# A change to a kernel

A Trainium2 kernel in Tile for eight cores. Each change is traced through the code before it is run; then its result is given, and at the end why.

## The inputs

From the reference program:

~~~python
kernel_name = 'mk_early_fusion_d1_tok_img1024_r4_4a9458'
~~~

The reference program's inputs, by name, type and shape, before any split over the cores:

~~~text
x: bfloat16 [64, 3, 64, 64]
txt: bfloat16 [64, 128, 256]
L0_tok_W: bfloat16 [256, 768]
L0_tok_b: bfloat16 [256]
L0_tok_pos_emb: bfloat16 [16, 256]
L0_attn_qkv_w: bfloat16 [768, 256]
L0_attn_qkv_b: bfloat16 [768]
L0_attn_fc_w: bfloat16 [256, 256]
L0_attn_fc_b: bfloat16 [256]
L0_ffn_w_ln1: bfloat16 [256]
L0_ffn_Wq: bfloat16 [256, 1024]
L0_ffn_Wkva: bfloat16 [256, 64]
L0_ffn_Wkvb: bfloat16 [32, 512]
L0_ffn_Wo: bfloat16 [1024, 256]
L0_ffn_w_ln2: bfloat16 [256]
L0_ffn_Wgate: bfloat16 [256, 8]
L0_ffn_expert_bias: bfloat16 [8]
L0_ffn_Wg: bfloat16 [8, 256, 128]
L0_ffn_Wu: bfloat16 [8, 256, 128]
L0_ffn_Wd: bfloat16 [8, 128, 256]
L0_ffn_sWg: bfloat16 [1, 256, 128]
L0_ffn_sWu: bfloat16 [1, 256, 128]
L0_ffn_sWd: bfloat16 [1, 128, 256]
~~~

## The kernel

This version passes the check below. Parts that the changes do not touch are left out, as marked.

~~~python
import numpy as np
from concourse import mybir
F32 = mybir.dt.float32
F16 = mybir.dt.float16
BF16 = mybir.dt.bfloat16
ALU = mybir.AluOpType
ACT = mybir.ActivationFunctionType
AX = mybir.AxisListType
NB = 8
T = 144
N = NB * T
NT = 9
EPS = 1e-5
GB = 2
NG = NB // GB
W = GB * T
NEG = -60000.0
def input_shard_spec():
    c = ("core_a", "core_b", "hbm")
    return {"x": (c, None, None, None), "txt": (c, None, None)}
def _consts():
    p = np.arange(128)
    parts16, off16, o = [], {}, 0
    def add(name, a):
        nonlocal o
        a = np.asarray(a, np.float32).reshape(128, -1)
        off16[name] = (o, a.shape[1])
        parts16.append(a)
        o += a.shape[1]
    add("ident", np.eye(128))
    e2 = np.zeros((128, 4, 128))
    for j in range(4):
        for t in range(4):
            e2[32 * j + 4 * t + j, t, :] = 1
    add("e2", e2)
    eimg = np.zeros((128, 2, 128))
    sel = np.zeros((128, 2, 128))
    for g in range(2):
        for c in range(128):
            eimg[g * 8 + c // 16, g, c] = 1
            for r in range(4):
                sel[c, g, 32 * r + g * 8 + c // 16] = 1
    e2c = e2.copy()
    for j in range(4):
        for c in (1, 2, 3):
            e2c[32 * j + 15 + c, :, 32 * c : 32 * c + 32] = 1
    add("e2c", e2c)
    add("m4c", np.stack([np.where(p < 32 * c, NEG, 0) for c in (1, 2, 3)], 1))
    b3 = np.zeros((128, 128))
    r3 = np.zeros((128, T))
    for j in range(4):
        for c in (1, 2, 3):
# ... lines 53 to 89 left out
def kernel(tc, ins, outs):
# ... lines 91 to 95 left out
    mm = nc.tensor.matmul
    V, S, G = nc.vector, nc.scalar, nc.gpsimd
    with (
        tc.sbuf_pool(name="const", bufs=1) as cp,
        tc.sbuf_pool(name="big", bufs=1) as bp,
        tc.sbuf_pool(name="work", bufs=2) as wp,
        tc.sbuf_pool(name="ppool", bufs=4) as ppool,
        tc.sbuf_pool(name="gp", bufs=2) as gp,
        tc.psum_pool(name="ps", bufs=2) as ps,
    ):
        S.preload_act_table_set("natural_log_exp_and_others")
        def dma(eng, o_, i_):
            eng.dma_start(out=o_, in_=i_)
        early = bp.tile([128, 8192], BF16, name="early", tag="early")
# ... lines 110 to 112 left out
        c32 = cp.tile([128, c32np.shape[1]], F32, name="c32")
        c16 = cp.tile([128, c16np.shape[1]], F16, name="c16")
        hb = bp.tile([128, NB, 256], BF16, name="hb", tag="hb")
        stg = bp.tile([128, 6144], BF16, name="stg", tag="STG")
# ... lines 117 to 119 left out
        rows = cp.tile([128, 1800], BF16, name="rows")
        pose = cp.tile([128, 256], BF16, name="pose")
# ... lines 122 to 135 left out
        RO = {}
# ... lines 137 to 144 left out
        wkva = cp.tile([128, 2, 64], BF16, name="wkva")
        dma(nc.sync, wkva[:], ins["L0_ffn_Wkva"].rearrange("(a p) d -> p a d", p=128))
        wkvb = cp.tile([64, 512], BF16, name="wkvb")
        for r in range(2):
            dma(nc.sync, wkvb[32 * r : 32 * r + 32, :], ins["L0_ffn_Wkvb"][:, :])
        wo = cp.tile([128, 4, 256], BF16, name="wo")
# ... lines 151 to 153 left out
        wgate = cp.tile([128, 2, 8], BF16, name="wgate")
        dma(nc.sync, wgate[:], ins["L0_ffn_Wgate"].rearrange("(a p) d -> p a d", p=128))
        wg = cp.tile([128, 9, 2, 128], BF16, name="wg")
        wu = cp.tile([128, 9, 2, 128], BF16, name="wu")
        wd = cp.tile([128, 9, 256], BF16, name="wd")
# ... lines 159 to 164 left out
        def C(name):
            o, w = off16[name]
            return c16[:, o : o + w]
        ident32 = c32[:, 0:128]
        cosT, sinT = c32[:, 128:272], c32[:, 272:416]
        mlo = c32[:, 416:417]
        ident16 = C("ident")
        bm8 = C("bm8").rearrange("p (h d) -> p h d", d=32)
        bm8g = bm8.unsqueeze(1)
        identb = cp.tile([128, 128], BF16, name="identb")
        V.tensor_copy(out=identb[:], in_=ident32)
        def pmm(shape=None, dt=F32):
            return ps.tile(shape or [128, 512], dt, name="pm", tag="mm")
        def evac(eng, o_, i_):
            if eng == "s":
                S.copy(out=o_, in_=i_)
            else:
                V.tensor_copy(out=o_, in_=i_)
        for k in range(6):
            (V if k % 2 else G).tensor_copy(
                out=xs2[:, k],
                in_=xs[:, k // 2, (k % 2) * 512 : (k % 2) * 512 + 512].rearrange("q (p n w) -> q n p w", p=8, n=4),
            )
        PT = bp.tile([128, 6, 32, 4], BF16, name="PT")
        tokT = bp.tile([128, 6, 256], BF16, name="tokT", tag="tokT")
# ... lines 190 to 193 left out
        for k in range(6):
            evac("v" if k % 2 else "s", PT[:, k].rearrange("p m n -> p n m"), pt[:, k])
        for half in range(2):
            pt = pmm([128, 3, 256], BF16)
            for k in range(3):
                for a in range(2):
                    kk = half * 3 + k
                    nc.tensor.transpose(out=pt[:, k, a * 128 : a * 128 + 128], in_=tokw[:, a, kk * 128 : kk * 128 + 128], identity=identb[:])
            evac("s" if half else "v", tokT[:, half * 3 : half * 3 + 3], pt[:])
        pimg = pmm([128, 256])
        mm(out=pimg[:], lhsT=C("selpos"), rhs=pose[:], start=True, stop=False)
        mm(out=pimg[:], lhsT=C("r0"), rhs=RO["L0_tok_b"], start=False, stop=False)
        for k in range(6):
            mm(out=pimg[:], lhsT=PT[:, k].rearrange("p m n -> p (m n)"), rhs=tokT[:, k, :], start=False, stop=(k == 5))
        h = bp.tile([128, NT, 256], F32, name="h")
        evac("v", h[:, 0], pimg[:])
        wQ = cp.tile([128, 2, 16, 2, 16], BF16, name="wQ")
        wK = cp.tile([128, 2, 16, 2, 16], BF16, name="wK")
        wV = cp.tile([128, 2, 16, 16], BF16, name="wV")
# ... lines 213 to 221 left out
        bQK = cp.tile([128, 2, 16, 2, 16], BF16, name="bQK")
        bV = cp.tile([128, 16, 16], BF16, name="bV")
# ... lines 224 to 236 left out
        cols = cp.tile([128, 16], F32, name="cols")
        evac("v", cols[:, 0:12], pcol[:, 0:12])
        V.tensor_scalar(out=cols[:, 12:16], in0=cols[:, 4:8], scalar1=mlo, scalar2=None, op0=ALU.mult)
        stat = bp.tile([128, NT, 6], F32, name="stat")
        mv1 = bp.tile([128, NT, 2], F32, name="mv1")
        rs1 = bp.tile([128, NT], F32, name="rs1")
        mvg = bp.tile([128, 2, NG, 3, 2], F32, name="mvg")
        V.memset(mvg[:], 1.0)
        xn = bp.tile([128, NT, 256], F32, name="xn")
        xTh = bp.tile([128, 2, N], F16, name="xTh")
        xTl = bp.tile([128, 2, N], F16, name="xTl")
        xrT = xTh
        xmT = xTl[:].rearrange("p k (g n) -> p k g n", g=NG)
        OT = bp.tile([128, 4, N], F16, name="OT")
        nh6 = cp.tile([128, 6], F32, name="nh6")
        V.memset(nh6[:], -0.5)
        def stats(o_, src, q, i):
            V.bn_stats(out=stat[q, i], in_=src)
            V.bn_aggr(out=o_, in_=stat[q, i])
        def ln1_stats(*idx):
            for i in idx:
                stats(mv1[:, i], h[:, 0] if i == 0 else hb[:, i - 1], slice(0, 128), i)
            n_ = len(idx)
            sl = slice(idx[0], idx[0] + n_)
            tv = wp.tile([128, 3], F32, name="tv", tag="tv")
            V.tensor_scalar(out=tv[:, 0:n_], in0=mv1[:, sl, 1], scalar1=EPS, scalar2=None, op0=ALU.add)
            G.tensor_tensor(out=rs1[:, sl], in0=tv[:, 0:n_], in1=nh6[:, 0:n_], op=ALU.pow)
        def ln1_apply(*idx):
            for i in idx:
                src = h[:, 0] if i == 0 else hb[:, i - 1]
                V.tensor_scalar(out=xn[:, i], in0=src, scalar1=mv1[:, i, 0:1], scalar2=rs1[:, i : i + 1], op0=ALU.subtract, op1=ALU.mult)
        def ln1_T(*idx):
# ... lines 269 to 274 left out
            for k in range(2):
                if idx == (0,):
                    hi, lo = (x_[:, k, :, 0:16] for x_ in xv)
                    src = pt[:, k, 0].rearrange("p (b n) -> p b n", n=16)
                else:
                    hi, lo = (x_[:, k, idx[0] - 1 : idx[0] + 1, 16:T] for x_ in xv)
                    src = pt[:, k]
                S.copy(out=hi, in_=src)
                V.tensor_tensor(out=lo, in0=src, in1=hi, op=ALU.subtract)
            for i in idx:
                src = h[:, 0] if i == 0 else hb[:, i - 1]
                G.tensor_tensor(out=h[:, i], in0=src, in1=xn[:, i], op=ALU.add)
        def ln1(g):
            idx = (1 + 2 * g, 2 + 2 * g)
            ln1_stats(*idx)
            yield
            ln1_apply(*idx)
            yield
            ln1_T(*idx)
            yield
        OTi = {}
        def image_cols(key, g):
            oi = gp.tile([128, 4, GB, 16], F16, name="OTi", tag="OTi", bufs=2)
            G.tensor_copy(out=oi[:], in_=OT[:, :, g * W : g * W + W].rearrange("p t (b n) -> p t b n", n=T)[:, :, :, 0:16])
            OTi[key] = oi
        def pieces(g):
            for bi in range(GB):
                yield bi, slice(0, 128), 1 + GB * g + bi
            yield 2, slice(32 * g, 32 * g + 32), 0
        def outproj(g, key, w_, bias, dst, prev, z):
            pf = pmm([128, 2, 256])
            for bi in range(GB):
                c0 = (GB * g + bi) * T + 16
                for t in range(4):
                    mm(out=pf[:, bi], lhsT=OT[:, t, c0 : c0 + 128], rhs=w_[:, t], start=(t == 0), stop=(t == 3 and bias is None))
                if bias is not None:
                    mm(out=pf[:, bi], lhsT=C("r0"), rhs=bias, start=False, stop=True)
            ti = slice(1 + GB * g, 1 + GB * g + GB)
# ... lines 313 to 315 left out
            for t in range(4):
                mm(out=pi[q], lhsT=OTi[key][:, t].rearrange("p b n -> p (b n)"), rhs=w_[:, t], start=(t == 0), stop=(t == 3 and bias is None))
            if bias is not None:
                mm(out=pi[q], lhsT=C("r0")[:, 0:32], rhs=bias, start=False, stop=True)
            V.tensor_tensor(out=dst[q, 0], in0=pi[q], in1=prev[q, 0], op=ALU.add)
            for s_, q_, i in pieces(g):
                stats(mvg[q_, z, g, s_], dst[q_, i], q_, i)
        def fc(g):
            outproj(g, (1, g), fcT, RO["L0_attn_fc_b"], h, h, 0)
            yield
            tv = wp.tile([128, 2, 3], F32, name="tv2", tag="tv2")
# ... lines 327 to 329 left out
            rg = wp.tile([128, 2, 3], F32, name="rg", tag="rg")
            G.tensor_tensor(out=rg[:].rearrange("p a b -> p (a b)"), in0=tv[:].rearrange("p a b -> p (a b)"), in1=nh6[:], op=ALU.pow)
            yield
            xr = wp.tile([128, 3, 256], F32, name="xr", tag="xr")
# ... lines 334 to 348 left out
        lg = bp.tile([128, NG, 3, 8], F32, name="lg")
        V.memset(lg[:], 0.0)
        comb = cp.tile([128, NG, 3, 128], F16, name="comb")
        combT = bp.tile([128, N], F16, name="combT", tag="tokT")
        obi = bp.tile([128, 256], BF16, name="obi")
        def wo_gate(g):
            outproj(g, (2, g), wo, None, xn, xn, 1)
            yield
            tv = wp.tile([128, 3], F32, name="tv", tag="tv")
            mu, v_ = mvg[:, 1, g, :, 0], mvg[:, 1, g, :, 1]
            V.tensor_tensor(out=tv[:], in0=mu, in1=mu, op=ALU.mult)
            V.scalar_tensor_tensor(out=tv[:], in0=tv[:], scalar=EPS, in1=v_, op0=ALU.add, op1=ALU.add)
            rg = wp.tile([128, 3], F32, name="rg1", tag="rg1")
            G.tensor_tensor(out=rg[:], in0=tv[:], in1=nh6[:, 0:3], op=ALU.pow)
            yield
            xm = wp.tile([128, 3, 256], F32, name="xm", tag="xr")
            for s_, q, i in pieces(g):
                V.tensor_scalar(out=xm[q, s_], in0=xn[q, i], scalar1=rg[q, s_ : s_ + 1], scalar2=None, op0=ALU.mult)
            for s_, q, i in pieces(g):
                G.tensor_tensor(out=h[q, i], in0=h[q, i], in1=xn[q, i], op=ALU.add)
            yield
            q = slice(32 * g, 32 * g + 32)
            for k in range(2):
                kc = slice(k * 128, k * 128 + 128)
                pt = pmm([128, W])
                for bi in range(GB):
                    nc.tensor.transpose(out=pt[:, bi * 128 : bi * 128 + 128], in_=xm[:, bi, kc], identity=ident32)
                nc.tensor.transpose(out=pt[:, 256:288], in_=xm[q, 2, kc], identity=ident32[q, q])
                S.activation(out=xmT[:, k, g], in_=pt[:], func=ACT.Copy, bias=0.0, scale=cols[:, 10 + k : 11 + k])
            yield
            pg = pmm([128, 3, 8])
            for s_, q_, i in pieces(g):
                n_ = q_.stop - q_.start
                for k in range(2):
                    mm(out=pg[q_, s_], lhsT=xmT[:, k, g, s_ * 128 : s_ * 128 + n_], rhs=wgate[:, k], start=(k == 0), stop=False)
                mm(out=pg[q_, s_], lhsT=C("r0")[:, 0:n_], rhs=RO["L0_ffn_expert_bias"], start=False, stop=True)
            V.tensor_copy(out=lg[:, g, 0:2], in_=pg[:, 0:2])
            V.tensor_copy(out=lg[q, g, 2], in_=pg[q, 2])
            yield
            l3 = lg[:, g]
            m1 = wp.tile([128, 3], F32, name="m1", tag="m1")
            m2 = wp.tile([128, 3], F32, name="m2", tag="m2")
            eq = wp.tile([128, 3, 8], F32, name="eq", tag="eq")
            l2 = wp.tile([128, 3, 8], F32, name="l2", tag="l2")
            bc = lambda a: a[:].unsqueeze(2).to_broadcast([128, 3, 8])
            V.tensor_reduce(out=m1[:], in_=l3, axis=AX.X, op=ALU.max)
            V.tensor_tensor(out=eq[:], in0=l3, in1=bc(m1), op=ALU.is_ge)
            V.scalar_tensor_tensor(out=l2[:], in0=eq[:], scalar=-1e30, in1=l3, op0=ALU.mult, op1=ALU.add)
            V.tensor_reduce(out=m2[:], in_=l2[:], axis=AX.X, op=ALU.max)
            V.tensor_tensor(out=eq[:], in0=l3, in1=bc(m2), op=ALU.is_ge)
            V.tensor_tensor(out=l2[:], in0=l3, in1=bc(m1), op=ALU.subtract)
            S.activation(out=l2[:], in_=l2[:], func=ACT.Exp)
            yield
            V.tensor_tensor(out=l2[:], in0=l2[:], in1=eq[:], op=ALU.mult)
            V.tensor_reduce(out=m2[:], in_=l2[:], axis=AX.X, op=ALU.add)
            V.reciprocal(out=m2[:], in_=m2[:])
            V.tensor_tensor(out=comb[:, g, :, 0:8], in0=l2[:], in1=bc(m2), op=ALU.mult)
            yield
            yield
            pc = pmm([128, W])
            for bi in range(GB):
                mm(out=pc[:, bi * 128 : bi * 128 + 128], lhsT=comb[:, g, bi], rhs=ident16, start=True, stop=True)
            mm(out=pc[:, 256:288], lhsT=comb[q, g, 2], rhs=ident16[q, q], start=True, stop=True)
            S.copy(out=combT[:, g * W : g * W + W], in_=pc[:])
            yield
        mbuf = []
        def moe(g):
            if not mbuf:
                mbuf.append(bp.tile([128, 2, 9, W], F16, name="hh", tag="STG"))
                mbuf.append(bp.tile([128, 2, 8, 512], BF16, name="every_all", tag="early"))
            hh, ev = (m_[:, g % 2] for m_ in mbuf)
            for e in range(9):
                pg = ps.tile([128, 2, 512], F32, name="pg", tag="S")
                for z, w in enumerate((wg, wu)):
                    for k in range(2):
                        mm(out=pg[:, z, 0:W], lhsT=w[:, e, k], rhs=xmT[:, k, g], start=(k == 0), stop=(k == 1))
                sg = wp.tile([128, W], F16, name="sg", tag="sg", bufs=3)
                S.activation(out=sg[:], in_=pg[:, 0, 0:W], func=ACT.Silu)
                if e < 8:
                    pc = pmm()
                    mm(out=pc[:, 0:W], lhsT=C("e8")[:, e * 128 : e * 128 + 128], rhs=combT[:, g * W : g * W + W], start=True, stop=True)
                    sc = wp.tile([128, W], F16, name="sc", tag="sc", bufs=3)
                    V.tensor_tensor(out=sc[:], in0=pc[:, 0:W], in1=sg[:], op=ALU.mult)
                else:
                    sc = sg
                V.tensor_tensor(out=hh[:, e], in0=pg[:, 1, 0:W], in1=sc[:], op=ALU.mult)
                yield
            py = ps.tile([128, 2, 256], F32, name="py", tag="po", bufs=1)
            pyi = ps.tile([128, 256], F32, name="pyi", tag="pz", bufs=1)
            q = slice(32 * g, 32 * g + 32)
            for bi in range(GB):
                for e in range(9):
                    mm(out=py[:, bi], lhsT=hh[:, e, bi * 128 : bi * 128 + 128], rhs=wd[:, e], start=(e == 0), stop=(e == 8))
            for e in range(9):
                mm(out=pyi[q], lhsT=hh[:, e, 256:288], rhs=wd[:, e], start=(e == 0), stop=(e == 8))
            ob = wp.tile([128, 512], BF16, name="ob", tag="ob", bufs=2)
            V.tensor_tensor(out=ob[:].rearrange("p (b d) -> p b d", b=2), in0=py[:], in1=h[:, 1 + GB * g : 1 + GB * g + GB], op=ALU.add)
            V.tensor_tensor(out=obi[q], in0=pyi[q], in1=h[q, 0], op=ALU.add)
            dst = out.rearrange("(r b) n d -> n r b d", r=8)
            def share(every, mine):
                with tc.collective(replica_groups=[list(range(8))], shared_outs=[every], sems=1) as cc:
                    (recv,) = cc.sems
                    inc = cc.remote_dma_broadcast_einops(every, mine, remote_sem=recv, repeat="R p f -> S p R f")
                    cc.wait_inc(recv, inc, acquire=[every])
            share(ev, ob[:])
            for bi in range(GB):
                (nc.sync, nc.scalar)[bi % 2 if g == NG - 1 else 0].dma_start(out=dst[16:T, :, GB * g + bi, :], in_=ev[:, :, bi * 256 : bi * 256 + 256])
            if g == NG - 1:
                evi = bp.tile([128, 8, 256], BF16, name="evi", tag="hb")
                share(evi[:], obi[:])
                for b in range(NB):
                    (nc.sync, nc.scalar)[b % 2].dma_start(out=dst[0:16, :, b, :], in_=evi[16 * b : 16 * b + 16])
            yield
        M4 = [cp.tile([128, GB, 4, 32], F16, name=f"M4_{i}") for i in range(2)]
        bdb = [cp.tile([128, 3, 4, GB, 4, 16], F16, name=f"bdb{i}") for i in range(3)]
        bdr = [cp.tile([128, 1, GB, 4, 16], F16, name=f"bdr{i}") for i in range(3)]
# ... lines 465 to 471 left out
        def bd(dst, src, nt, nb, eng):
            for j in range(4):
                q = slice(32 * j, 32 * j + 32)
                iv = src[q, 0:nt, 0:W].rearrange("p t (b n) -> p t b n", n=T)[:, :, :, 0:16]
                eng[j % len(eng)].tensor_copy(out=dst[q, 0:nt, :, j, :], in_=iv)
        def block(bi):
            return slice(bi * T, bi * T + T)
        def bn(ap, nb):
            return ap.rearrange("p (b n) -> p b n", b=nb)
        def bcast(ap, p_, n_):
            return ap.unsqueeze(1).to_broadcast([p_, GB, n_])
        nb = GB
        mTs = {}
        def maxima(key, hf, terms, causal):
            mx = wp.tile([128, GB, 8], F32, name="mx", tag="mx")
            mxd = wp.tile([128, GB, 16], F16, name="mxd", tag="mxd")
            def image():
                kn = 16 if causal else T
                si = pmm()
                if causal:
                    mm(out=si[:, 0 : nb * 16], lhsT=ident16, rhs=bcast(C("dSi"), 128, 16), start=True, stop=False, skip_group_check=True)
                for bi in range(nb):
                    for tt in range(2):
                        t = 2 * hf + tt
                        for ti, (Q, Qb, K, Kb, ksh) in enumerate(terms):
                            mm(
                                out=si[64 * tt : 64 * tt + 64, bi * kn : bi * kn + kn],
                                lhsT=Qb[:, t, bi].rearrange("p a c -> p (a c)"),
                                rhs=K[:, 0 if ksh else t, bi * T : bi * T + kn],
                                start=(ti == 0 and not causal),
                                stop=(ti == len(terms) - 1),
                                skip_group_check=True,
                            )
                mxi = wp.tile([128, GB], F32, name="mxi", tag="mxi")
                V.tensor_reduce(out=mxi[:], in_=bn(si[:, 0 : nb * kn], nb), axis=AX.X, op=ALU.max)
                V.scalar_tensor_tensor(
                    out=mxd[:],
                    in0=mxi[:].unsqueeze(2).to_broadcast([128, nb, 16]),
                    scalar=-1.0,
                    in1=bcast(C("msk16"), 128, 16),
                    op0=ALU.mult,
                    op1=ALU.mult,
                )
            for k_ in range(4):
                tt, half = divmod(k_, 2)
                t = 2 * hf + tt
                st = ps.tile([128, 2, 512], F32, name="st", tag="S")
                if causal:
                    for jj in range(2):
                        q = slice(32 * (half * 2 + jj), 32 * (half * 2 + jj) + 32)
                        mm(
                            out=bn(st[:, jj, 0:W], nb)[:, :, 48:T],
                            lhsT=C("b3")[q],
                            rhs=bcast(C("r3")[q, 48:T], 32, T - 48),
                            start=True,
                            stop=False,
                            skip_group_check=True,
                        )
                    for jj in range(2):
                        for r in range(4):
                            q = slice(32 * r, 32 * r + 32)
                            mm(
                                out=bn(st[q, jj, 0:W], nb)[:, :, 16 + 32 * r : 48 + 32 * r],
                                lhsT=ident16[q, q],
                                rhs=bcast(C("dS")[q], 32, 32),
                                start=False,
                                stop=False,
                                skip_group_check=True,
                            )
                for bi in range(nb):
                    for ti, (Q, Qb, K, Kb, ksh) in enumerate(terms):
                        for jj in range(2):
                            q = slice(32 * (half * 2 + jj), 32 * (half * 2 + jj) + 32)
                            mm(
                                out=st[:, jj, block(bi)],
                                lhsT=Q[q, t, bi * T + 16 : bi * T + T],
                                rhs=K[q, 0 if ksh else t, block(bi)],
                                start=(ti == 0 and not causal),
                                stop=(ti == len(terms) - 1),
                                skip_group_check=True,
                            )
                    if bi < nb - 1:
                        yield
                V.tensor_reduce(
                    out=mx[:, :, 2 * k_ : 2 * k_ + 2].rearrange("p b j -> p j b"),
                    in_=st[:, :, 0:W].rearrange("p j (b n) -> p j b n", n=T),
                    axis=AX.X,
                    op=ALU.max,
                )
                if k_ == 2:
                    image()
                yield
            m4 = M4[hf]
            V.tensor_scalar(
                out=m4[:, :, :, 8 * hf : 8 * hf + 8],
                in0=mx[:].unsqueeze(2).to_broadcast([128, nb, 4, 8]),
                scalar1=-1.0,
                scalar2=None,
                op0=ALU.mult,
            )
            yield
            pm = pmm()
            for bi in range(nb):
                mm(out=pm[:, bi * T + 16 : bi * T + T], lhsT=m4[:, bi].rearrange("p a c -> p (a c)"), rhs=ident16, start=True, stop=True)
            mm(out=bn(pm[:, 0:W], nb)[:, :, 0:16], lhsT=C("sel")[:, hf * 128 : hf * 128 + 128], rhs=mxd[:], start=True, stop=True)
            mT = wp.tile([128, W], F16, name="mT", tag="mT")
            S.copy(out=mT[:], in_=pm[:, 0:W])
            mTs[key, hf] = mT
            yield
        def probs(key, hf, terms, Vt, Vi, scale, causal):
            c0 = key[1] * W
            mT = mTs[key, hf]
            n0 = 16 if causal else 0
            n = T - n0
            Wt = nb * n
            Pi = ppool.tile([128, W], F16, name="Pi", tag="Pi", bufs=2)
            si = pmm()
            mm(out=si[:, 0:W], lhsT=C("eimg")[:, hf * 128 : hf * 128 + 128], rhs=mT[:], start=True, stop=False, skip_group_check=True)
            if causal:
                mm(out=bn(si[:, 0:W], nb)[:, :, 0:16], lhsT=ident16, rhs=bcast(C("dTi"), 128, 16), start=False, stop=False, skip_group_check=True)
            for bi in range(nb):
                for tt in range(2):
                    t = 2 * hf + tt
                    for ti, (Q, Qb, K, Kb, ksh) in enumerate(terms):
                        mm(
                            out=si[64 * tt : 64 * tt + 64, block(bi)],
                            lhsT=Kb[:, 0 if ksh else t, bi].rearrange("p a c -> p (a c)"),
                            rhs=Q[:, t, block(bi)],
                            start=False,
                            stop=(ti == len(terms) - 1),
                            skip_group_check=True,
                        )
            S.activation(out=Pi[:], in_=si[:, 0:W], func=ACT.Exp, scale=scale)
            Ps = {}
            def pv(tt):
                t = 2 * hf + tt
                po = ps.tile([128, 512], F32, name="po", tag="po", bufs=1)
                pz = ps.tile([128, 512], F32, name="pz", tag="pz", bufs=1)
                hb_ = tt * 4
                for bi in range(nb):
                    for src in range(2):
                        for dst in (1, 0):
                            for j in range(4):
                                q = slice(32 * j, 32 * j + 32)
                                if src == 0:
                                    rhs = Ps[tt, j // 2][:, j % 2, bi * n : bi * n + n]
                                    lw = (Vt[:, bi, t * 4 + j, :], C("ones"))[dst]
                                    cs = slice(bi * T + n0, bi * T + T)
                                else:
                                    rhs = Pi[:, block(bi)]
                                    lw = (Vi[:, bi, t * 4 + j, :], C("bm8")[:, (hb_ + j) * 32 : (hb_ + j) * 32 + 32])[dst]
                                    cs = block(bi)
                                mm(out=(po, pz)[dst][q, cs], lhsT=lw, rhs=rhs, start=(src == 0), stop=(src == 1), skip_group_check=True)
                zs = wp.tile([128, W], F32, name="zs", tag="f1")
                S.activation(out=zs[:], in_=pz[:, 0:W], func=ACT.Ln)
                S.activation(out=zs[:], in_=zs[:], func=ACT.Exp, scale=-1.0)
                V.tensor_tensor(out=OT[:, t, c0 : c0 + W], in0=po[:, 0:W], in1=zs[:], op=ALU.mult)
            for k_ in range(4):
                tt, half = divmod(k_, 2)
                t = 2 * hf + tt
                st = ps.tile([128, 2, 512], F32, name="st", tag="S")
                for jj in range(2):
                    q = slice(32 * (half * 2 + jj), 32 * (half * 2 + jj) + 32)
                    mm(
                        out=st[:, jj, 0:Wt],
                        lhsT=C("e2c" if causal else "e2")[q, t * 128 : t * 128 + 128],
                        rhs=bn(mT[q, :], nb)[:, :, n0:T],
                        start=True,
                        stop=False,
                        skip_group_check=True,
                    )
                for bi in range(nb):
                    for ti, (Q, Qb, K, Kb, ksh) in enumerate(terms):
                        for jj in range(2):
                            q = slice(32 * (half * 2 + jj), 32 * (half * 2 + jj) + 32)
                            mm(
                                out=st[:, jj, bi * n : bi * n + n],
                                lhsT=K[q, 0 if ksh else t, bi * T + 16 : bi * T + T],
                                rhs=Q[q, t, bi * T + n0 : bi * T + T],
                                start=False,
                                stop=(ti == len(terms) - 1 and not causal),
                                skip_group_check=True,
                            )
                    if bi < nb - 1:
                        yield
                if causal:
                    for jj in range(2):
                        for r in range(4):
                            q = slice(32 * r, 32 * r + 32)
                            mm(
                                out=bn(st[q, jj, 0:Wt], nb)[:, :, 32 * r : 32 * r + 32],
                                lhsT=ident16[q, q],
                                rhs=bcast(C("dT")[q], 32, 32),
                                start=False,
                                stop=True,
                                skip_group_check=True,
                            )
                P = ppool.tile([128, 2, W], F16, name="P", tag="P")
                S.activation(out=P[:, :, 0:Wt], in_=st[:, :, 0:Wt], func=ACT.Exp, scale=scale)
                Ps[tt, half] = P
                if k_ == 2:
                    pv(0)
                yield
            yield
            pv(1)
            if hf == 1:
                image_cols(key, key[1])
            yield
        ab = {}
        def gtile(name, shape, bufs=3):
            return gp.tile(shape, F16, name=name, tag=name, bufs=bufs)
        def qkv1(gi):
            bb = bdb[gi % 3]
            b0, nb = GB * gi, GB
            cs = slice(b0 * T, b0 * T + W)
            QH, QL, K2 = (gtile(n_, [128, 4, W]) for n_ in ("gA", "gB", "gC"))
            for t in range(4):
                for wt, z in ((wQ, 0), (wK, 1)):
                    pq = pmm()
                    for k in range(2):
                        lw = wt[:, k, 4 * t : 4 * t + 4].rearrange("p a b c -> p (a b c)")
                        mm(out=pq[:, 0:W], lhsT=lw, rhs=xTh[:, k, cs], start=(k == 0), stop=False)
                        mm(out=pq[:, 0:W], lhsT=lw, rhs=xTl[:, k, cs], start=False, stop=(k == 1))
                    if z == 0:
                        S.activation(out=QH[:, t, 0:W], in_=pq[:, 0:W], func=ACT.Identity, bias=cols[:, t : t + 1], scale=1.0)
                        V.scalar_tensor_tensor(out=QL[:, t, 0:W], in0=pq[:, 0:W], scalar=cols[:, t : t + 1], in1=QH[:, t, 0:W], op0=ALU.add, op1=ALU.subtract)
                    else:
                        hm = wp.tile([128, W], F16, name="hm", tag="hm")
                        S.activation(out=hm[:, 0:W], in_=pq[:, 0:W], func=ACT.Identity, bias=cols[:, 12 + t : 13 + t], scale=mlo)
                        V.scalar_tensor_tensor(out=K2[:, t, 0:W], in0=pq[:, 0:W], scalar=cols[:, 4 + t : 5 + t], in1=hm[:, 0:W], op0=ALU.add, op1=ALU.subtract)
                    yield
            Vt, Vi = (gtile(n_, [128, GB, 16, 32]) for n_ in ("gVt", "gVi"))
            ximg = gtile("ximg", [128, 2, 2, 128], 2)
            vimg = gtile("vimg", [128, 16, 2, 16], 2)
            for q_, xT in enumerate((xTh, xTl)):
                iv = xT[:, :, cs].rearrange("p k (b n) -> p k b n", n=T)[:, :, :, 0:16]
                G.tensor_copy(out=ximg[:, q_, :, 0 : nb * 16].rearrange("p k (b n) -> p k b n", n=16), in_=iv)
            def vproj(pv, lw, np_):
                for k in range(2):
                    for q_ in range(2):
                        mm(out=pv, lhsT=lw(q_, k), rhs=wV[:, k], start=(k == 0 and q_ == 0), stop=False)
                mm(out=pv, lhsT=C("r0")[:, 0:np_], rhs=bV[:], start=False, stop=True)
            np_ = nb * 16
            pvi = pmm([128, 16, 16])
            vproj(pvi[0:np_], lambda q_, k: ximg[:, q_, k, 0:np_], np_)
            S.copy(out=vimg[0:np_, :, 0], in_=pvi[0:np_])
            V.tensor_tensor(out=vimg[0:np_, :, 1], in0=pvi[0:np_], in1=vimg[0:np_, :, 0], op=ALU.subtract)
            for bi in range(nb):
                pv = pmm([128, 16, 16])
                vproj(pv[:], lambda q_, k: (xTh, xTl)[q_][:, k, (b0 + bi) * T + 16 : (b0 + bi) * T + T], 128)
                S.copy(out=Vt[:, bi, :, 0:16], in_=pv[:])
                V.tensor_tensor(out=Vt[:, bi, :, 16:32], in0=pv[:], in1=Vt[:, bi, :, 0:16], op=ALU.subtract)
                pr = pmm()
                mm(out=pr[:], lhsT=C("rep")[0:np_, bi * 128 : bi * 128 + 128], rhs=vimg[0:np_].rearrange("p h a d -> p (h a d)"), start=True, stop=True)
                V.tensor_tensor(
                    out=Vi[:, bi].rearrange("p (g h) d -> p g (h d)", g=2),
                    in0=pr[:].rearrange("p (g c) -> p g c", g=2),
                    in1=C("bm8").unsqueeze(1).to_broadcast([128, 2, 256]),
                    op=ALU.mult,
                )
                yield
            for z, src in enumerate((QH, QL, K2)):
                bd(bb[:, z], src, 4, nb, (V, G))
            ab[1, gi] = ([(QH, bb[:, 0], K2, bb[:, 2], False), (QL, bb[:, 1], K2, bb[:, 2], False)], Vt, Vi)
            yield
        def proj2(gi):
            bb, br = bdb[(NG + gi) % 3], bdr[(NG + gi) % 3]
            b0, nb = GB * gi, GB
            cs = slice(b0 * T, b0 * T + W)
            QN, QR, KN = (gtile(n_, [128, 4, W]) for n_ in ("gA", "gB", "gC"))
            KR = gtile("gD", [128, 1, W])
            Vt, Vi = (gtile(n_, [128, GB, 16, 32]) for n_ in ("gVt", "gVi"))
            lat = gtile("lat", [64, W], 2)
            lrep = gtile("lrep", [64, GB, 8, 16], 2)
            cb = cosT.unsqueeze(1).to_broadcast([128, nb, T])
            sb = sinT.unsqueeze(1).to_broadcast([128, nb, T])
            def proj(po_, w):
                for k in range(2):
                    mm(out=po_, lhsT=w(k), rhs=xrT[:, k, cs], start=(k == 0), stop=(k == 1))
            def rope(dst, wa, ws):
                pa = pmm()
                proj(pa[:, 0:W], wa)
                ra = wp.tile([128, GB, T], F32, name="ra", tag="f1")
                V.tensor_tensor(out=ra[:, 0:nb], in0=pa[:, 0:W].rearrange("p (b n) -> p b n", n=T), in1=cb, op=ALU.mult)
                pb = pmm()
                proj(pb[:, 0:W], ws)
                rb = wp.tile([128, GB, T], F32, name="rb", tag="f2")
                V.tensor_tensor(out=rb[:, 0:nb], in0=pb[:, 0:W].rearrange("p (b n) -> p b n", n=T), in1=sb, op=ALU.mult)
                G.tensor_tensor(out=dst, in0=ra[:, 0:nb].rearrange("p b n -> p (b n)"), in1=rb[:, 0:nb].rearrange("p b n -> p (b n)"), op=ALU.add)
            pl = pmm()
            proj(pl[0:64, 0:W], lambda k: wkL[:, k].rearrange("p a c -> p (a c)"))
            S.copy(out=lat[:, 0:W], in_=pl[0:64, 0:W])
            V.tensor_tensor(out=lat[32:64, 0:W], in0=pl[32:64, 0:W], in1=lat[32:64, 0:W], op=ALU.subtract)
            lv_ = lat[:, 0:W].rearrange("p (b n) -> p b n", n=T)[:, :, 0:16]
            G.tensor_copy(out=lrep[:, 0:nb], in_=lv_.unsqueeze(2).to_broadcast([64, nb, 8, 16]))
            rope(KR[:, 0, 0:W], lambda k: wkR[:, k].rearrange("p a c -> p (a c)"), lambda k: wkS[:, k].rearrange("p a b c -> p (a b c)"))
            bd(br, KR, 1, nb, (G, V))
            yield
            for t in range(4):
                pk = pmm()
                mm(out=pk[:, 0:W], lhsT=wkvb[:, t * 128 : t * 128 + 128], rhs=lat[:, 0:W], start=True, stop=True)
                S.copy(out=KN[:, t, 0:W], in_=pk[:, 0:W])
                pq = pmm()
                proj(pq[:, 0:W], lambda k: wqN[:, k, 4 * t : 4 * t + 4].rearrange("p a c -> p (a c)"))
                S.copy(out=QN[:, t, 0:W], in_=pq[:, 0:W])
                rope(QR[:, t, 0:W], lambda k: wqR[:, k, 4 * t : 4 * t + 4].rearrange("p a c -> p (a c)"), lambda k: wqS[:, k, 4 * t : 4 * t + 4].rearrange("p a b c -> p (a b c)"))
                yield
            for bi in range(nb):
                pv = pmm()
                mm(out=pv[:], lhsT=lat[:, bi * T + 16 : bi * T + T], rhs=wkvb[:], start=True, stop=True)
                S.copy(out=Vt[:, bi], in_=pv[:].rearrange("p (h d) -> p h d", d=32))
                pv2 = pmm()
                mm(out=pv2[:], lhsT=lrep[:, bi].rearrange("p a c -> p (a c)"), rhs=wkvb[:], start=True, stop=True)
                V.tensor_tensor(
                    out=Vi[:, bi].rearrange("p (g h) d -> p g (h d)", g=2),
                    in0=pv2[:].rearrange("p (g c) -> p g c", g=2),
                    in1=C("bm8").unsqueeze(1).to_broadcast([128, 2, 256]),
                    op=ALU.mult,
                )
                yield
            for z, src in enumerate((QN, QR, KN)):
                bd(bb[:, z], src, 4, nb, (V, G))
            ab[2, gi] = ([(QN, bb[:, 0], KN, bb[:, 2], False), (QR, bb[:, 1], KR, br, True)], Vt, Vi)
            yield
        def drain(*gens):
            gens = list(gens)
            while gens:
                for g_ in list(gens):
                    if next(g_, gens) is gens:
                        gens.remove(g_)
        units = [(a, g, hf) for a in (1, 2) for g in range(NG) for hf in range(2)]
        def mgen(n):
            a, g, hf = units[n]
            if hf == 0:
                finish((qkv1, proj2)[a - 1], g)
            yield from maxima((a, g), hf, ab[a, g][0], a == 2)
        def pgen(n):
            a, g, hf = units[n]
            terms, Vt, Vi = ab[a, g]
            yield from probs((a, g), hf, terms, Vt, Vi, (0.25, 0.125)[a - 1], a == 2)
        aux = {}
        def finish(fn, g):
            drain(aux.pop((fn, g), iter(())))
        def once(fn, *args):
            fn(*args)
            yield
        fcDD = cp.tile([128, 2, 16, 2, 16], BF16, name="fcDD")
        wqN = cp.tile([128, 2, 16, 32], BF16, name="wqN")
        wqR = cp.tile([128, 2, 16, 32], BF16, name="wqR")
        wqS = cp.tile([128, 2, 16, 16, 2], BF16, name="wqS")
        wkL = cp.tile([128, 2, 2, 32], BF16, name="wkL")
        wkR = cp.tile([128, 2, 4, 32], BF16, name="wkR")
        wkS = cp.tile([128, 2, 4, 16, 2], BF16, name="wkS")
        fcT = cp.tile([128, 4, 256], BF16, name="fcT")
        def late_weights():
            G.memset(comb[:], 0.0)
            for dup in range(2):
                for a in range(2):
                    G.tensor_copy(out=fcDD[:, a, :, dup, :], in_=fcw[:, a].rearrange("p (h d) -> p h d", d=16))
            for k in range(2):
                hv = wq[:, k].rearrange("p (h e) -> p h e", e=64)
                G.tensor_copy(out=wqN[:, k], in_=hv[:, :, 0:32])
                G.tensor_copy(out=wqR[:, k], in_=hv[:, :, 32:64])
                pr = hv[:, :, 32:64].rearrange("p h (i two) -> p h i two", two=2)
                G.tensor_scalar(out=wqS[:, k, :, :, 0], in0=pr[:, :, :, 1], scalar1=-1.0, scalar2=None, op0=ALU.mult)
                G.tensor_copy(out=wqS[:, k, :, :, 1], in_=pr[:, :, :, 0])
                kl = wkva[:, k, 0:32].unsqueeze(1)
                kp = wkva[:, k, 32:64].rearrange("p (i two) -> p i two", two=2).unsqueeze(1)
                G.tensor_copy(out=wkL[:, k], in_=kl.to_broadcast([128, 2, 32]))
                G.tensor_copy(out=wkR[:, k], in_=wkva[:, k, 32:64].unsqueeze(1).to_broadcast([128, 4, 32]))
                G.tensor_scalar(out=wkS[:, k, :, :, 0], in0=kp[:, :, :, 1].to_broadcast([128, 4, 16]), scalar1=-1.0, scalar2=None, op0=ALU.mult)
                G.tensor_copy(out=wkS[:, k, :, :, 1], in_=kp[:, :, :, 0].to_broadcast([128, 4, 16]))
            yield
        def fct_():
            pt = pmm([128, 4, 256], BF16)
            for t in range(4):
                for a in range(2):
                    nc.tensor.transpose(out=pt[:, t, a * 128 : a * 128 + 128], in_=fcDD[:, a, 4 * t : 4 * t + 4].rearrange("p a b c -> p (a b c)"), identity=identb[:])
            evac("v", fcT[:], pt[:])
            yield
        starts = {
            0: [(ln1, 1, 1), (qkv1, 1, 2)],
            5: [(ln1, 2, 1)],
            8: [(qkv1, 2, 2)],
            10: [(ln1, 3, 1)],
            14: [(fc, 0, 1), (qkv1, 3, 2)],
            22: [(fc, 1, 1), (proj2, 0, 2)],
            30: [(fc, 2, 1), (proj2, 1, 2)],
            38: [(fc, 3, 1), (proj2, 2, 2)],
            46: [(wo_gate, 0, 1), (proj2, 3, 2)],
            54: [(wo_gate, 1, 1)],
            62: [(wo_gate, 2, 1)],
        }
        moes = {58: 0}
        E_ = mybir.EngineType
        with tc.manual_schedule(engines={E_.PE, E_.Activation}):
            ln1_stats(1, 2)
            ln1_apply(1, 2)
            ln1_T(1, 2)
            ln1_stats(0)
            ln1_apply(0)
            ln1_T(0)
            drain(qkv1(0))
            late = []
            core = []
            for step in range(70):
                if step < 64 and step % 4 == 0:
                    core.append(mgen(step // 4))
                if step >= 5 and (step - 5) % 4 == 0 and (step - 5) // 4 < 16:
                    core.append(pgen((step - 5) // 4))
                for fn, g, rate in starts.get(step, ()):
                    if fn is qkv1:
                        finish(ln1, g)
                    if fn is proj2:
                        finish(fc, g)
                    aux[fn, g] = fn(g)
                    late.append(((fn, g), rate))
                if step == 2:
                    drain(late_weights())
                if step == 8:
                    drain(fct_())
                if step in moes:
                    finish(wo_gate, moes[step])
                    drain(moe(moes[step]))
                for sub in range(2):
                    for g_ in list(core):
                        if next(g_, core) is core:
                            core.remove(g_)
                for key, rate in late:
                    if key in aux:
                        for _ in range(rate):
                            if next(aux[key], aux) is aux:
                                del aux[key]
                                break
            drain(*core)
            finish(wo_gate, 1)
            drain(wo_gate(3), moe(1), aux.pop((wo_gate, 2), iter(())))
            drain(moe(2))
            drain(moe(3))
~~~

## The check

Each version is built for the chip and then run in the instruction-level simulator with its race detector on. The run must end, and the outputs must be finite and agree with the reference within bounds. A version can fail by a data race, a semaphore race, a deadlock, NaN or inf, wrong values, a read of memory that it has not written, or a refusal by the build. The simulator fills memory that was never written with NaN and refuses most reads of bytes that still belong to an earlier tile. Tile gives a tile its slot at its first write; tiles of one tag take their slots in the order in which the code first writes them, while other ready work may be reordered; a deadlock over slots is found when the kernel is built. The race detector takes semaphore waits and drains, with what follows from them, as order. Queue order serves between TensorE's matmuls and transposes, except in the row-tile case below; on another engine it does not order a compute instruction's write after an earlier compute instruction's read, whatever the distance. It also counts as data races, when nothing orders them, two engines on one PSUM bank and 32-partition quadrant, reads included; two matmuls from different row tiles of one tiling mode into one bank and quadrant; and two Pool instructions in which different Q7 cores both read or both write the same 16 partitions, the cores being counted from each operand's start partition. A wait on an engine's compute instruction covers its earlier compute instructions. Most reads of SBUF or PSUM bytes last written under another tensor's name are refused, padding included.

## Change 1, to the kernel above

~~~diff
--- before.py
+++ after.py
@@ -12,6 +12,7 @@
 NT = 9
 EPS = 1e-5
 GB = 2
+WARM = 1
 NG = NB // GB
 W = GB * T
 NEG = -60000.0
@@ -558,6 +559,7 @@
                     axis=AX.X,
                     op=ALU.max,
                 )
+                yield
                 if k_ == 2:
                     image()
                 yield
@@ -577,6 +579,7 @@
             mT = wp.tile([128, W], F16, name="mT", tag="mT")
             S.copy(out=mT[:], in_=pm[:, 0:W])
             mTs[key, hf] = mT
+            yield
             yield
         def probs(key, hf, terms, Vt, Vi, scale, causal):
             c0 = key[1] * W
@@ -603,10 +606,15 @@
                         )
             S.activation(out=Pi[:], in_=si[:, 0:W], func=ACT.Exp, scale=scale)
             Ps = {}
+            pzs = []
+            def warm():
+                if not pzs:
+                    pzs.append(ps.tile([128, 512], F32, name="pz", tag="pz", bufs=1))
+                mm(out=pzs[0][:], lhsT=ident16, rhs=C("e2"), start=True, stop=True, skip_group_check=True)
             def pv(tt):
                 t = 2 * hf + tt
                 po = ps.tile([128, 512], F32, name="po", tag="po", bufs=1)
-                pz = ps.tile([128, 512], F32, name="pz", tag="pz", bufs=1)
+                pz = pzs.pop() if pzs else ps.tile([128, 512], F32, name="pz", tag="pz", bufs=1)
                 hb_ = tt * 4
                 for bi in range(nb):
                     for src in range(2):
@@ -629,6 +637,9 @@
             for k_ in range(4):
                 tt, half = divmod(k_, 2)
                 t = 2 * hf + tt
+                if k_ % 2:
+                    for _ in range(WARM):
+                        warm()
                 st = ps.tile([128, 2, 512], F32, name="st", tag="S")
                 for jj in range(2):
                     q = slice(32 * (half * 2 + jj), 32 * (half * 2 + jj) + 32)
@@ -669,9 +680,11 @@
                 P = ppool.tile([128, 2, W], F16, name="P", tag="P")
                 S.activation(out=P[:, :, 0:Wt], in_=st[:, :, 0:Wt], func=ACT.Exp, scale=scale)
                 Ps[tt, half] = P
+                yield
                 if k_ == 2:
                     pv(0)
                 yield
+            yield
             yield
             pv(1)
             if hf == 1:
@@ -716,11 +729,13 @@
             vproj(pvi[0:np_], lambda q_, k: ximg[:, q_, k, 0:np_], np_)
             S.copy(out=vimg[0:np_, :, 0], in_=pvi[0:np_])
             V.tensor_tensor(out=vimg[0:np_, :, 1], in0=pvi[0:np_], in1=vimg[0:np_, :, 0], op=ALU.subtract)
+            yield
             for bi in range(nb):
                 pv = pmm([128, 16, 16])
                 vproj(pv[:], lambda q_, k: (xTh, xTl)[q_][:, k, (b0 + bi) * T + 16 : (b0 + bi) * T + T], 128)
                 S.copy(out=Vt[:, bi, :, 0:16], in_=pv[:])
                 V.tensor_tensor(out=Vt[:, bi, :, 16:32], in0=pv[:], in1=Vt[:, bi, :, 0:16], op=ALU.subtract)
+                yield
                 pr = pmm()
                 mm(out=pr[:], lhsT=C("rep")[0:np_, bi * 128 : bi * 128 + 128], rhs=vimg[0:np_].rearrange("p h a d -> p (h a d)"), start=True, stop=True)
                 V.tensor_tensor(
@@ -753,6 +768,7 @@
                 proj(pa[:, 0:W], wa)
                 ra = wp.tile([128, GB, T], F32, name="ra", tag="f1")
                 V.tensor_tensor(out=ra[:, 0:nb], in0=pa[:, 0:W].rearrange("p (b n) -> p b n", n=T), in1=cb, op=ALU.mult)
+                yield
                 pb = pmm()
                 proj(pb[:, 0:W], ws)
                 rb = wp.tile([128, GB, T], F32, name="rb", tag="f2")
@@ -764,22 +780,26 @@
             V.tensor_tensor(out=lat[32:64, 0:W], in0=pl[32:64, 0:W], in1=lat[32:64, 0:W], op=ALU.subtract)
             lv_ = lat[:, 0:W].rearrange("p (b n) -> p b n", n=T)[:, :, 0:16]
             G.tensor_copy(out=lrep[:, 0:nb], in_=lv_.unsqueeze(2).to_broadcast([64, nb, 8, 16]))
-            rope(KR[:, 0, 0:W], lambda k: wkR[:, k].rearrange("p a c -> p (a c)"), lambda k: wkS[:, k].rearrange("p a b c -> p (a b c)"))
+            yield
+            yield from rope(KR[:, 0, 0:W], lambda k: wkR[:, k].rearrange("p a c -> p (a c)"), lambda k: wkS[:, k].rearrange("p a b c -> p (a b c)"))
             bd(br, KR, 1, nb, (G, V))
             yield
             for t in range(4):
                 pk = pmm()
                 mm(out=pk[:, 0:W], lhsT=wkvb[:, t * 128 : t * 128 + 128], rhs=lat[:, 0:W], start=True, stop=True)
                 S.copy(out=KN[:, t, 0:W], in_=pk[:, 0:W])
+                yield
                 pq = pmm()
                 proj(pq[:, 0:W], lambda k: wqN[:, k, 4 * t : 4 * t + 4].rearrange("p a c -> p (a c)"))
                 S.copy(out=QN[:, t, 0:W], in_=pq[:, 0:W])
-                rope(QR[:, t, 0:W], lambda k: wqR[:, k, 4 * t : 4 * t + 4].rearrange("p a c -> p (a c)"), lambda k: wqS[:, k, 4 * t : 4 * t + 4].rearrange("p a b c -> p (a b c)"))
+                yield
+                yield from rope(QR[:, t, 0:W], lambda k: wqR[:, k, 4 * t : 4 * t + 4].rearrange("p a c -> p (a c)"), lambda k: wqS[:, k, 4 * t : 4 * t + 4].rearrange("p a b c -> p (a b c)"))
                 yield
             for bi in range(nb):
                 pv = pmm()
                 mm(out=pv[:], lhsT=lat[:, bi * T + 16 : bi * T + T], rhs=wkvb[:], start=True, stop=True)
                 S.copy(out=Vt[:, bi], in_=pv[:].rearrange("p (h d) -> p h d", d=32))
+                yield
                 pv2 = pmm()
                 mm(out=pv2[:], lhsT=lrep[:, bi].rearrange("p a c -> p (a c)"), rhs=wkvb[:], start=True, stop=True)
                 V.tensor_tensor(
@@ -854,13 +874,18 @@
             5: [(ln1, 2, 1)],
             8: [(qkv1, 2, 2)],
             10: [(ln1, 3, 1)],
-            14: [(fc, 0, 1), (qkv1, 3, 2)],
-            22: [(fc, 1, 1), (proj2, 0, 2)],
-            30: [(fc, 2, 1), (proj2, 1, 2)],
-            38: [(fc, 3, 1), (proj2, 2, 2)],
-            46: [(wo_gate, 0, 1), (proj2, 3, 2)],
-            54: [(wo_gate, 1, 1)],
-            62: [(wo_gate, 2, 1)],
+            14: [(qkv1, 3, 2)],
+            15: [(fc, 0, 1)],
+            22: [(proj2, 0, 4)],
+            23: [(fc, 1, 1)],
+            30: [(proj2, 1, 4)],
+            31: [(fc, 2, 1)],
+            38: [(proj2, 2, 4)],
+            39: [(fc, 3, 1)],
+            46: [(proj2, 3, 4)],
+            47: [(wo_gate, 0, 1)],
+            55: [(wo_gate, 1, 1)],
+            63: [(wo_gate, 2, 1)],
         }
         moes = {58: 0}
         E_ = mybir.EngineType
@@ -893,16 +918,15 @@
                 if step in moes:
                     finish(wo_gate, moes[step])
                     drain(moe(moes[step]))
-                for sub in range(2):
+                for sub in range(3):
                     for g_ in list(core):
                         if next(g_, core) is core:
                             core.remove(g_)
-                for key, rate in late:
-                    if key in aux:
-                        for _ in range(rate):
-                            if next(aux[key], aux) is aux:
-                                del aux[key]
-                                break
+                    if sub:
+                        for key, rate in late:
+                            for _ in range((rate + 2 - sub) // 2):
+                                if key in aux and next(aux[key], aux) is aux:
+                                    del aux[key]
             drain(*core)
             finish(wo_gate, 1)
             drain(wo_gate(3), moe(1), aux.pop((wo_gate, 2), iter(())))
~~~

### Trace

1. The diff, hunk by hunk.
- `WARM = 1`: a constant.
- `maxima`: a `yield` after the score `tensor_reduce`, and a second one after `mTs[key, hf] = mT`.
- `probs`: `warm()` first-writes a `pz` tile (tag "pz", bufs=1, one bank) with a 512-column matmul. `pv` takes that tile from `pzs`. `warm` runs at k_ = 1 and 3. New yields stand after `Ps[tt, half] = P` and before `pv(1)`.
- `qkv1`: yields after the `vimg` writes and between `Vt` and `pr`.
- `proj2`: `rope` becomes a generator holding `ra` (tag "f1") over a yield; both calls become `yield from`; more yields are added.
- `starts`: fc and wo_gate move one step later, and proj2 gets rate 4.
- Main loop: three core passes a step, with late work after passes 1 and 2.

2. Is the warm matmul legal? `mm(out=pzs[0][:], lhsT=ident16, rhs=C("e2"), ...)`: `e2` is (128, 4, 128), so 512 columns, and `ident16` is 128 by 128. Both are slices of `c16`, F16 in SBUF. The output is 128 x 512 F32, exactly 2 KiB, one bank. The Trainium skill (PSUM) gives 512 fp32 as the limit of one matmul. The bytes are the constants that `probs` already reads. Legal, and finite.

3. Can the warm result leak into the sums? Warm sets the written bits on all 512 columns. `pv` then issues into `pz[q, cs]` with `start=(src == 0)`, for each j. By the skill's PSUM page, such a start clears the bits of the whole bank on the written quadrant and overwrites its own columns. Causal case, bi=0: src 0 writes columns 16..143; src 1 writes 0..143, finding 0..15 clear (overwrite) and the rest set (add). bi=1: src 0 clears again and writes 160..287; src 1 covers 144..287, overwriting 144..159. Data of bi=0 is kept. `Ln` reads only `pz[:, 0:W]`, 288 columns, all rewritten. All these matmuls contract over 128 rows, so no row tiles differ, and TensorE order serves. No leak.

4. Is the single "pz" slot requested by anyone while warm holds it? Segments of `probs`, one per `next`: k0 = 1,2,3; k1 = 4,5,6; k2 = 7,8,9; k3 = 10,11,12; 13 and 14 empty; 15 = `pv(1)`. Warm runs in 4 and 10, `pv(0)` in 9, `pv(1)` in 15. So the slot is held over 4..9 and 10..15. Warm in 10 waits for the `Ln` of 9, which stands in the ordered Activation stream, is traced before that warm and depends only on earlier work.
The next pgen starts four steps later, 12 passes, so its segments 1..3 fall on passes 13..15 and its warm on pass 16, after `pv(1)` on pass 15. No crossing between units.

5. Does moe(0) at step 58 request "pz" while it is held? `pyi` has tag "pz". Pgen 12 starts at step 53 and runs 15 passes through step 57, so its `pv(1)` is out. Pgen 13 starts at 57 and has done segments 1..3; its warm is segment 4, in step 58 after `drain(moe(...))`. The slot is free. Pgen 15 starts at 65 and finishes segment 15 in step 69, before the later moe calls. "po" is taken only inside `pv` or moe. No cycle is found.
Outproj's `pi` allocation is among the omitted lines. Its tag cannot be read; if it were "pz", step 15 would conflict. No printed line shows that.

6. Tag "S", two buffers: can three `st` be open? Each `st` opens in segment 3k+1 and closes in 3k+2. Mgen and pgen start on pass 0 of a step, so all open on pass 0 and close on pass 1. At step 4n+4, mgen n is in segments 13..15 without `st`, mgen n+1 in 1..3 and pgen n-1 in 10..12: two open. At step 4n+5 pgen n-1 is in 13..15 (no `st`), pgen n in 1..3 and mgen n+1 in 4..6: two again. moe's `pg` comes at a step boundary, with none open.

7. Does `mT` exist before probs reads it? Maxima: k_ segments 1..12, m4 in 13, mT in 14. Pass 14 lies in step 4n+4; pgen n starts in 4n+5. For n=0 that is step 4 against 5; for n=15, step 64 against 65. Closed. With two mT buffers, mT(n) has its last read in segment 10 at step 4n+8, before mT(n+2) in 4n+12.

8. `P`, bufs=4, and `Pi`, bufs=2: P0' of the next unit comes on pass 14 and reuses P0, whose readers were in segment 9. P1' (pass 17) reuses P1. P2 and P3 are read on pass 15. `Pi'` on pass 13 uses the second slot. These hold.

9. Can the open `ra` block "f1"? Rate 4 gives (4+1)//2 = 2 nexts after pass 1 and 2 after pass 2. Between two nexts at most two core passes run. `zs` allocations come six passes apart, so at most one falls while `ra` is open: two live tiles in two buffers. `rb` follows and the Pool add frees `ra`. `pa` is consumed before the yield, so no "mm" tile stays open. The lambdas read `t` after the yield, but the loop has not advanced. No unconverted `rope` call remains.

10. Are late generators ready? qkv1 has 8+1+4+1 = 14 yields, at two a step seven steps: qkv1(1) covers 0..6, needed at 8; qkv1(3) covers 14..20, needed at 24. proj2 has 3+16+4+1 = 24, six steps: 22..27 against 32, and 46..51 against 56. `finish` closes leftovers anyhow.

11. Ring reuse. proj2(0) at 22 takes qkv1(1)'s gA slot and `bdb[1]`; pgen 3 ran 17..21. proj2(3) at 46 follows pgen 9 (41..45), including `bdr[1]`. qkv1(3) at 14 follows pgen 1 (9..13). Every old reader is issued first.

12. Moved fc and wo_gate: image_cols (1,0) comes at step 13, fc(0) at 15; (1,3) at 37, fc(3) at 39 and `finish(fc, 3)` at 46. (2,0) at 45, wo_gate(0) at 47, finished at 58. (2,2) at 61, wo_gate(2) at 63. OTi has two buffers: (1,2) at 29 reuses (1,0), read at 15. (2,2) at 61 reuses (2,0), read at 47. The rest of wo_gate(2) drains beside moe(1), before moe(2).

13. Weighing: the riskiest new access is the `pz` tile held over yields in a one-buffer tag. `pzs.pop()`, with `pv(1)` on pass 15 and the next warm on pass 16, closes it, and `start=(src == 0)` closes the values. The residue is the unseen `pi` tag. The forecast is a pass.

Verdict before the run: it passes the check (chance of passing: 88 in 100).

### Result

The version passed the check.

## Why change 1 passed

A near version deadlocked:

~~~text
concourse.bass_interp.DeadlockException: Deadlock detected!
Tile pz_932 (needed by I-933, InstMatmult from kernel.py::613) is waiting for a slot of tag 'pz' (without tag= or offset=, a tile's tag is its name) of pool 'ps' (bufs=1); all of that tag's slots are held by pz_864.
If the tiles on a line above must be live at the same time, raise bufs= for their tag or give some of them another tag.
Core 0, ins I-935, InstMatmult from kernel.py::646 deadlocked waiting for instruction I-933, InstMatmult from kernel.py::613 to start in instruction I-935
[cut]
~~~

From that version to this one:

~~~diff
--- before.py
+++ after.py
@@ -638,5 +638,5 @@
                 tt, half = divmod(k_, 2)
                 t = 2 * hf + tt
-                if k_ != 2:
+                if k_ % 2:
                     for _ in range(WARM):
                         warm()
~~~

The risky place is the "pz" tag: `bufs=1`, with a tile that `warm()` writes first and `pv` releases only passes later. With the printed yields, `probs` reaches k_ = 3 in segment 10 and `pv(1)` in segment 15. The next unit starts 12 passes later, so its segments 1 to 3 fall on passes 13 to 15 and its segment 4 on pass 16. `if k_ % 2:` puts its first `warm()` in segment 4, one pass after `pv(1)` has been issued.

The near version's `if k_ != 2:` also warms at k_ = 0, which is segment 1, pass 13. The earlier unit's tile, taken at k_ = 3, is then still unreleased: the `Ln` that ends its use is in `pv(1)`, on pass 15. TensorE is in `manual_schedule`, so the warm matmul stands ahead of the matmuls of `pv(1)`, and neither can go.

The message fits: pz_932 needs the slot that pz_864 holds, at I-933, likely the next unit's first warm; I-935, likely the following `st` matmul, waits on I-933. The deciding rule is the stated slot rule together with the code's issue order.

On a chip. No chip run of this version is shown, and a pass in the simulator leaves that open.

The trace in hindsight. The forecast was right. Step 4 decided it: warm in segments 4 and 10, release in 9 and 15, next unit's warm on pass 16. Recounting its passes, the 14 and 24 yields of step 10 and the ring reuse of step 11 gives the same numbers.

Step 5 left one doubt on omitted lines: the tag of outproj's `pi`. Had it been "pz", fc(0) at step 15 would have met a held tile; the run shows no deadlock there, though the tag itself stays unprinted. Step 4 does not test the condition `if k_ % 2:` against a warm at k_ = 0, the case that the near version shows to fail.

To carry over. When a one-buffer PSUM tile is taken early and held across yields of overlapping generators under a fixed TensorE order, count the passes from each first write to its release and check that the next unit's first write is issued after that release.
